# A change to a kernel

A Trainium2 kernel in raw Bass. Each change is traced through the code before it is run; then its result is given, and at the end why.

## The inputs

The reference program's inputs, by name, type and shape:

~~~text
x: float32 [32, 128, 144]
cond_1152: float32 [32, 144]
L0_cond_W_qkv: float32 [144, 432]
L0_cond_b_qkv: float32 [432]
L0_cond_W_proj: float32 [144, 144]
L0_cond_b_proj: float32 [144]
L0_cond_W_fc1: float32 [144, 576]
L0_cond_b_fc1: float32 [576]
L0_cond_W_fc2: float32 [576, 144]
L0_cond_b_fc2: float32 [144]
L0_cond_W_ada: float32 [144, 864]
L0_cond_b_ada: float32 [864]
L1_cond_w_adaln: float32 [144, 864]
L1_cond_b_adaln: float32 [864]
L1_cond_w_qkv: float32 [144, 432]
L1_cond_b_qkv: float32 [432]
L1_cond_w_proj: float32 [144, 144]
L1_cond_b_proj: float32 [144]
L1_cond_w_gate: float32 [144, 4]
L1_cond_w1: float32 [4, 144, 576]
L1_cond_b1: float32 [4, 576]
L1_cond_w2: float32 [4, 576, 144]
L1_cond_b2: float32 [4, 144]
L2_cond_ln1_w: float32 [144]
L2_cond_ln1_b: float32 [144]
L2_cond_wq: float32 [144, 144]
L2_cond_wk: float32 [144, 144]
L2_cond_wv: float32 [144, 144]
L2_cond_wo: float32 [144, 144]
L2_cond_wo_b: float32 [144]
L2_cond_ln2_w: float32 [144]
L2_cond_ln2_b: float32 [144]
L2_cond_fc1_w: float32 [144, 576]
L2_cond_fc1_b: float32 [576]
L2_cond_fc2_w: float32 [576, 144]
L2_cond_fc2_b: float32 [144]
L2_cond_ada_w: float32 [144, 864]
L2_cond_ada_b: float32 [864]
L3_cond_P: float32 [144, 64]
L3_cond_W: float32 [2016, 144]
L3_cond_b: float32 [2016]
~~~

## The kernel

This version passes the check below. Parts that the changes do not touch are left out, as marked.

~~~python
import numpy as np
import concourse.bass as bass
from concourse import mybir
from contextlib import ExitStack
F32 = mybir.dt.float32
F32R = mybir.dt.float32r
ALU = mybir.AluOpType
ACT = mybir.ActivationFunctionType
AX = mybir.AxisListType
NB, T, C = 32, 128, 144
NH, HD = 16, 9
LAYERS = 3
# ... lines 13 to 31 left out
NP = NB // 2
NL = NP + MT // 2
# ... lines 34 to 42 left out
def wait(eng, sem, value):
    if isinstance(value, int) and value <= 0:
        return
    eng.wait_ge(sem, value)
def cut(start, size):
    return slice(start, start + size) if isinstance(start, int) else bass.ds(start, size)
def program(nc, d, out, gates_dram, skew_dram):
    ctx = ExitStack()
    with ctx:
# ... lines 52 to 92 left out
        VAf = sb("VA", [128, 4 * NH * HP + 32])
        VA = VAf[:, 0:4 * NH * HP].rearrange("p (b h w) -> p b h w", b=4, h=NH)
# ... lines 95 to 156 left out
        s_st0, s_var, s_ln = sem("first_stats"), sem("variance_ready"), sem("rstd_steps")
        xh_ready, xt_done = sem("xh_ready"), sem("xt_done")
        hf_ready, hhi_ready, h_ready = sem("hf_ready"), sem("hhi_ready"), sem("h_ready")
        qkv_ps, qk_hi, qk_lo, v_ev, va_set = (sem("qkv_product"), sem("qk_high"), sem("qk_low"), sem("v_ready"), sem("va_set"))
        h3_set, va_zero = sem("h3_set"), sem("values_cleared")
        qk_turn, qk_rd, qk_dup, qt_set = sem("qk_turned"), sem("qk_ready"), sem("qk_doubled"), sem("qt_set")
        s1_done, max_done = sem("s1_done"), sem("max_done")
        mt_done, mrow = sem("max_transposed"), sem("max_row_written")
        s2_done, exp_done = sem("s2_done"), sem("exp_done")
        pv_done, ot_ev = sem("pv_done"), sem("ot_copied")
# ... lines 167 to 199 left out
        def n_h(l, mlp):
            return l * (NP + NM + 1) + mlp * (NP + 1)
# ... lines 202 to 209 left out
        def qkv_bank(pn, s):
            return PS[3 if pn % NP == 0 and s else 4]
        def turn_bank(pn, j):
# ... lines 213 to 222 left out
        def _(sp):
# ... lines 224 to 257 left out
            for l in range(LAYERS):
# ... lines 259 to 261 left out
                wait(sp, f2_done, n_unit(l) * MT)
# ... lines 263 to 267 left out
                def sp_step(b, u):
                    wait(sp, res_done, n_batch(l, 0) + b - 3)
                    sp.dma_start(gate[:, u, :], gates_dram[cut(b, 1), 2 * l * C:(2 * l + 1) * C]
                                 .broadcast_to([128, C])).then_inc(gate_ld[u], 16)
                def load_mlp_gate(m, par):
                    wait(sp, res_done, n_batch(l, 1) + MT * (m - 1) if m > 1 else n_batch(l, 0))
# ... lines 274 to 292 left out
                if l == 0:
                    sp.wait_ge(pv_done, NB)
# ... lines 295 to 313 left out
        def _(dve):
# ... lines 315 to 341 left out
            def first_stats(q):
                dve.wait_ge(ld_x[q], 16)
                for b in range(8 * q, 8 * q + 8):
                    V.bn_stats(st6[:, b:b + 1, :], xb(b)).then_inc(s_st0, 1)
            def columns(l, ps):
                dve.wait_ge(s_ct, 1 if l == 0 else LAYERS)
                V.tensor_copy(col0[:, l, :, :], ps[:, 0:128].rearrange("p (k n) -> p k n", k=4))
                V.tensor_copy(col1[:, l, :, :], ps[0:S3, 128:256].rearrange("p (k n) -> p k n", k=4)).then_inc(s_cev, 1)
# ... lines 350 to 420 left out
            def normalise(b, slot):
                mu, rs = mean[:, cut(b, 1)], rstd[:, cut(b, 1)]
                V.tensor_scalar(xh[:, slot, 0:C0], xb(b, 0, C0), mu, rs, ALU.subtract, ALU.mult)
                tail = xh[:, slot, C0:XW].rearrange("p (k c) -> p k c", k=3)[:, :, 0:C1 - 1]
                src = xb(b, C0, C).rearrange("p (o c) -> p o c", o=1).broadcast_to([128, 3, C1 - 1])
                V.tensor_scalar(tail, src, mu, rs, ALU.subtract, ALU.mult).then_inc(xh_ready, 1)
            def low_parts(par, n0, n1):
                V.tensor_tensor(hlo[:, par, n0:n1], hf[:, n0:n1], hhi[:, par, n0:n1].bitcast(F32), ALU.subtract)
                V.scalar_tensor_tensor(h3[0:S3, par, n0:n1], hshi[:, n0:n1].bitcast(F32), K[0:S3, K_MH:K_MH + 1], hs[:, n0:n1],
                                       ALU.mult, ALU.add).then_inc(h_ready, 1)
            def gated(y_ps, g, b):
                V.tensor_tensor(ytmp[:, b % 2, :], y_ps, g, ALU.mult).then_inc(y_read, 1)
            def added(ny, n, b):
                dve.wait_ge(y_read, ny + 1)
                V.tensor_tensor(xb(b), xb(b), ytmp[:, b % 2, :], ALU.add).then_inc(x_new, 1)
                dve.wait_ge(x_new, n + 1)
                dve.wait_ge(s_const, 1)
                V.bn_stats(st6[:, cut(b, 1), :], xb(b)).then_inc(res_done, 1)
            def attention(l):
                def h_second(P):
# ... lines 441 to 448 stand in the diff
                    last.then_inc(qk_lo, 1)
                def row_max(b, a):
                    dve.wait_ge(s1_done, 2 * (NB * l + b) + a + 1)
                    V.tensor_reduce(nmax.rearrange("p (s w) -> p s w", w=HP)[:, 2 * a:2 * a + 2, 3 * HD:3 * HD + G],
                                    PSA[:, :].rearrange("p (r g k) -> p r g k", r=2, g=G),
                                    AX.X, ALU.max, negate=True).then_inc(max_done, 1)
                def max_row(b, u):
                    dve.wait_ge(mt_done, NB * l + b + 1)
                    q = Q[:, u // 2, :, (u % 2) * 128:(u % 2) * 128 + 128]
                    V.tensor_tensor(q, q.bitcast(F32), PS[5][:, 0:128].rearrange("p (o n) -> p o n", o=1).broadcast_to([128, G, 128]),
                                    ALU.add).then_inc(mrow, 1)
                def back_heads(b):
                    rows = tail_bank(b)[:, 0:256].rearrange("p (s w) -> p s w", w=HP)[:, :, 0:2 * (HD + 1)]
                    return rows.rearrange("p s (j w) -> p s j w", j=2)
                def inverse_sums(b, u):
                    dve.wait_ge(otr_done, NB * l + b + 1)
                    V.reciprocal(rsum[:, u % 2, :].rearrange("p (s j) -> p s j", j=2), back_heads(b)[:, :, :, HD]).then_inc(rs_done, 1)
                def normalise_out(b, u):
                    dve.wait_ge(rs_done, NB * l + b + 1)
                    V.tensor_tensor(oq[:, u % 2, 0:C].rearrange("p (s j w) -> p s j w", j=2, w=HD),
                                    back_heads(b)[:, :, :, 0:HD],
                                    rsum[:, u % 2, :].rearrange("p (s j o) -> p s j o", j=2, o=1).broadcast_to([128, 8, 2, HD]),
# ... lines 471 to 477 stand in the diff
                        if dev:
                            deviation(*dev, k)
                    e, o = 2 * i, 2 * i + 1
# ... lines 481 to 490 stand in the diff
                    if at(2):
                        gated_at(e - 4, e % 4)
                    step(2)
                    if at(0):
                        row_max(e, 1)
                    if late:
                        late(1)
                    step(3)
                    if 0 <= o - 4 < NB:
# ... lines 500 to 512 stand in the diff
                        normalise((o + 4) % NB, o % 4)
                    step(7)
                    if at(0):
                        row_max(o, 0)
                    if late:
                        late(3)
                    step(8)
                    if 0 <= o - 4 < NB:
                        gated_at(o - 4, o % 4)
                    step(9)
                    if at(2):
                        update(e - 4)
                    step(10)
                    if at(0):
                        row_max(o, 1)
                    step(11)
                    if at(1):
                        inverse_sums(e - 2, e % 2)
                        normalise_out(e - 2, e % 2)
# ... lines 532 to 539 stand in the diff
                        dve.wait_ge(s_ln, 10 * rstd_part(*dev) + 10)
                def gated_at(b, u):
                    dve.wait_ge(y_done, NB * l + b + 1)
                    dve.wait_ge(gate_ld[u], 16 * (NB // 4 * l + b // 4 + 1))
# ... lines 544 to 550 stand in the diff
                    normalise_out(b + 1, 1)
                    if l != 1:
                        rows(2, 0)
                        ones()
                    gated_at(b + 1, 1)
                    update(b + 1)
                    inverse_sums(b + 2, 0)
                    normalise_out(b + 2, 0)
                    inverse_sums(b + 3, 1)
                    normalise_out(b + 3, 1)
                    gated_at(b + 2, 2)
                    update(b + 2)
                    gated_at(b + 3, 3)
                    low(1, 1)
                    update(b + 3)
                return pair, qk_low, h_second, passage
            def mlp(l, nxt):
                if nxt:
                    next_pair, next_low, next_second, next_passage = nxt
                def mlp_rows(m, par, part=range(MT)):
                    for s in part:
                        normalise(MT * m + s, MT * par + s)
                def mlp_low(m, par):
                    dve.wait_ge(hhi_ready, n_h(l, 1) + m + 1)
                    wait(dve, f1_done, n_f1(l) + FTOT[l] * (m - 1))
# ... lines 576 to 622 left out
                def exponent_start():
                    dve.wait_ge(sk_ld, 32)
                    dve.wait_ge(pv_done, 2 * NB)
# ... lines 626 to 673 left out
                def expert_sums(m, e, batches, gate_par=None, gr=None):
                    if l != 1 and batches[0] == 0:
                        wait(dve, res_done, n_batch(l, 1) + MT * m)
                        dve.wait_ge(m_gate[gate_par], 64 * (NM // 2 * l + gr + 1))
                    for s in batches:
                        n = (n_unit(l) + EXPERTS[l] * m + e) * MT + s
                        ps = PS[6 + s % 2][:, 0:C]
                        dve.wait_ge(f2_done, n + 1)
                        a = acc[:, s * C:(s + 1) * C]
                        if l != 1:
                            V.tensor_tensor(a, ps, mgate[:, gate_par, s * C:(s + 1) * C], ALU.mult).then_inc(acc_done, 1)
                        elif e == 0:
                            V.tensor_scalar(a, ps, cw[:, s * NE:s * NE + 1], None, ALU.mult).then_inc(acc_done, 1)
                        else:
                            V.scalar_tensor_tensor(a, ps, cw[:, s * NE + e:s * NE + e + 1], a, ALU.mult, ALU.add).then_inc(acc_done, 1)
# ... lines 689 to 720 left out
                def mlp_step(m, par):
# ... lines 722 to 746 left out
                    if not last:
# ... lines 748 to 751 left out
                        else:
                            normalise(0, 0)
                            normalise(1, 1)
# ... lines 755 to 757 left out
                    normalise(2, 2)
                    normalise(3, 3)
                    expert_sums(m, 2, range(1))
                    next_low(NP * (l + 1), 0)
                    expert_sums(m, 2, range(1, 2))
                    next_low(NP * (l + 1), 1)
# ... lines 764 to 770 left out
                def z_copy(q):
                    rows = slice((q // 4) * RD, (q // 4 + 1) * RD)
                    dve.wait_ge(z_ps, q + 1)
                    wait(dve, yy_ps, q - 1)
# ... lines 775 to 780 left out
                def dense_step(m, par):
# ... lines 782 to 789 left out
                    if m == 7 and nxt:
                        normalise(0, 0)
                        normalise(1, 1)
# ... lines 793 to 798 left out
                    if m == 7 and nxt:
                        normalise(2, 2)
                        normalise(3, 3)
# ... lines 802 to 815 left out
                    if turned:
                        rotated(m - 2)
                    if m == 2 and nxt:
                        qkv_split(l + 1)
                    if m == 5 and nxt:
                        deviations(l + 1, 0, 0)
                    if m == 7 and nxt:
                        next_low(NP * (l + 1), 0)
                        next_low(NP * (l + 1), 1)
                return mlp_rows, mlp_low, mlp_step if l == 1 else dense_step, mlp_out
            attentions = [attention(l) for l in range(LAYERS)]
            for l in range(LAYERS):
                pair, passage = attentions[l][0], attentions[l][3]
                rows, low, step, mlp_out = mlp(l, attentions[l + 1] if l + 1 < LAYERS else None)
                if l == 0:
                    constant_parts()
# ... lines 832 to 841 stand in the diff
                def ones():
                    V.memset(hm[64:65, HM_SLOT[0][4], :], 1.0)
                    dve.wait_ge(pv_done, NB * (l + 1))
                    V.memset(hm[64:65, HM_SLOT[0][9], :], 1.0).then_inc(hm_ones, 1)
                def late(s):
                    before(NM - 1, (NM - 1) % 2, (NM - 1) // 2, range(s, s + 1))
                for i in range(NP):
                    pair(i, late=late if l == 2 and i == 0 else None, dev=(l, 0, 1) if i == 1 else (l, 1, 0) if i == 11 else None)
                    if l == 0 and i == 0:
                        columns_rest()
                    if i in (3, 4, 5, 6):
                        mlp_split(l, i - 3)
                    if i >= NP - 2:
                        rows(1, 1, range(2 * (i - NP + 2), 2 * (i - NP + 3)))
                passage(rows, low, ones)
                for m in range(NM + (1, 0, 2)[l]):
                    step(m, m % 2)
                before = mlp_out
        @block.scalar
        def _(act):
# ... lines 862 to 870 left out
            def column_rows(l, ps):
                act.wait_ge(s_cps, l + 1)
                S.activation(crow[:, l, :], ps[:, 0:XW], ACT.Identity, bias=onec[:, 0:1]).then_inc(s_crow, 1)
# ... lines 874 to 889 left out
            def qkv_cast(l):
                wr, wr3 = raw(WQKV)
                act.wait_ge(ld_wq, 112 * (l + 1))
                wait(act, qkv_ps, NB * l)
# ... lines 894 to 906 left out
            def attention(l):
                def h_modulate(P):
                    act.wait_ge(xt_done, n_h(l, 0) + P + 1)
                    wait(act, h_ready, n_h(l, 0) + P)
                    n0, kind = 256 * (P == NP + 1), 2 * (P >= NP)
                    for s in range(2):
                        b = (2 * P + s) % NB
                        S.activation(hf[:, n0 + s * 128:n0 + (s + 1) * 128], PS[5][:, s * 128:(s + 1) * 128], ACT.Identity,
                                     scale=col0[:, l, kind + 1, b:b + 1], bias=col0[:, l, kind, b:b + 1])
                        last = S.activation(hs[:, n0 + s * 128:n0 + (s + 1) * 128], PS[5][0:S3, 256 + s * 128:256 + (s + 1) * 128],
                                            ACT.Identity, scale=col1[:, l, kind + 1, b:b + 1], bias=col1[:, l, kind, b:b + 1])
                    last.then_inc(hf_ready, 1)
                def h_high(P):
                    act.wait_ge(hf_ready, n_h(l, 0) + P + 1)
                    if P >= 2:
                        act.wait_ge(qkv_ps, 2 * (NP * l + min(P, NP) - 1))
                    else:
                        wait(act, f1_done, n_f1(l) - FTOT[l - 1] * (1 - P))
# ... lines 925 to 931 stand in the diff
                    if n < 2:
                        act.wait_ge(qt_set, 2)
                    if pn % NP == 0:
# ... lines 935 to 940 stand in the diff
                    n = 2 * pn + s
                    act.wait_ge(qk_hi, n + 1)
                    S.activation(qt_dup[s], qt[:, s, :, :, 0:HD].bitcast(F32), ACT.Copy).then_inc(qk_dup, 1)
                def qk_copy(pn, j):
                    s, n = j // 2, 4 * pn + j
                    act.wait_ge(qk_turn, n + 1)
                    wait(act, s2_done, 4 * (pn - 2) + 2 * s + 2)
                    S.activation((Q, KK)[j % 2][:, pn % 2, :, s * 128:(s + 1) * 128],
                                 turn_bank(pn, j)[:, :].rearrange("p (g n) -> p g n", g=G), ACT.Copy).then_inc(qk_rd, 1)
                def exps(b, u, a):
                    act.wait_ge(s2_done, 2 * (NB * l + b) + 2 - a)
                    if b == 0:
                        wait(act, f2_done, n_unit(l) * MT)
                    if l == 1 and b == 0:
                        act.wait_ge(sk_st, 64)
                    wait(act, pv_done, NB * l + b - 1)
                    S.activation(PT[:, u % 2, a, :], PSB[:, :], ACT.Exp, scale=float(HD) ** -0.5).then_inc(exp_done, 1)
                def out_copy(b, u):
                    n = NB * l + b
                    act.wait_ge(pv_done, n + 1)
                    wait(act, otr_done, n - 1)
                    S.activation(OTs[:, u % 2, :], PS[6][:, 0:256], ACT.Copy).then_inc(ot_ev, 1)
                def oT_copy(b, u):
                    n = NB * l + b
                    act.wait_ge(ot2_done, n + 1)
                    wait(act, y_done, n - 1)
                    S.activation(oT[:, u % 2, 0:128], tail_bank(b)[:, 0:128], ACT.Copy)
                    S.activation(oT[0:C1, u % 2, 128:256], tail_bank(b)[0:C1, 128:256], ACT.Copy).then_inc(oT_ev, 1)
                def pair(i, rest=None):
# ... lines 970 to 1017 stand in the diff
                    gelus(0, 0, 0, range(1))
                    oT_copy(b + 1, 1)
                    gelus(0, 0, 0, range(1, 2))
                    modulate(1, range(2))
                    out_copy(b + 3, 1)
                    oT_copy(b + 2, 0)
                    gelus(0, 0, 0, range(2, 4))
                    modulate(1, range(2, MT))
                    oT_copy(b + 3, 1)
                    cast(1, 1)
                return pair, h_modulate, h_high, qkv_high, qk_double, qk_copy, passage
            def mlp(l, nxt):
                if nxt:
                    next_pair, next_modulate, next_high, next_qkv_high, next_double, next_copy, next_passage = nxt
                def next_first():
                    for s in range(2):
                        next_qkv_high(NP * (l + 1), s)
                    next_double(NP * (l + 1), 0)
                    for j in range(2):
                        next_copy(NP * (l + 1), j)
                    next_modulate(1)
                gelu = ACT.Gelu if l == 2 else ACT.Gelu_apprx_tanh
                def mlp_modulate(m, part=range(MT)):
                    if part[0] == 0:
                        act.wait_ge(xt_done, n_h(l, 1) + m + 1)
                        wait(act, h_ready, n_h(l, 1) + m)
# ... lines 1044 to 1051 left out
                def mlp_cast_h(m, par):
                    act.wait_ge(hf_ready, n_h(l, 1) + m + 1)
                    wait(act, f1_done, n_f1(l) + FTOT[l] * (m - 1))
# ... lines 1055 to 1059 left out
                def gelus(m, par, e, part=None):
                    j0 = sum(FTILES[l][:e])
                    for j in range(j0, j0 + FTILES[l][e]) if part is None else part:
                        n = n_f1(l) + FTOT[l] * m + j
                        act.wait_ge(f1_done, n + 1)
                        if m:
                            wait(act, f2_done, (n_unit(l) + (4 * (m - 1) + 2 + e // 2 * 2 if l == 1 else m - 1)) * MT)
# ... lines 1067 to 1093 left out
                def x_copy(q):
                    act.wait_ge(t_ps, q + 1)
                    wait(act, z_ps, q - 1)
# ... lines 1097 to 1099 left out
                def zr_copy(q):
                    rows = slice((q // 4) * RD, (q // 4 + 1) * RD)
                    act.wait_ge(yy_ps, q + 1)
                    wait(act, o_ps, 2 * (q - 1))
# ... lines 1104 to 1139 left out
            attentions = [attention(l) for l in range(LAYERS)]
            qkv_cast(0)
            for l in range(LAYERS):
                pair = attentions[l][0]
                gelus, modulate, cast, step = mlp(l, attentions[l + 1] if l + 1 < LAYERS else None)
                if l == 0:
                    pair(-2)
                    pair(-1)
                for i in range(NP):
                    pair(i, rest=setup_rest if l == 0 and i == 0 else None)
                    if i in (2, 3, 4, 5):
                        mlp_cast(l, i - 2)
                attentions[l][6](gelus, modulate, cast)
                for m in range(NM + 2 * (l == LAYERS - 1)):
                    step(m, m % 2)
        @block.tensor
        def _(pe):
            mm = nc.tensor.matmul
            def column_products(l, ps):
                for src, s, first in ((AC0, sc0, True), (AC1, sc1, False)):
                    for kind in range(4):
                        last = mm(ps[kind * NB:(kind + 1) * NB, 0:XW], s[:, :], src[l][:, kind * XW:(kind + 1) * XW],
                                  start=first, stop=not first)
                last.then_inc(s_cps, 1)
            def columns_turn(l, ps):
                pe.wait_ge(s_crow, l + 1)
                nc.tensor.transpose(ps[:, 0:128], crow[:, l, 0:C0], ident)
                nc.tensor.transpose(ps[0:S3, 128:256], crow[:, l, C0:XW], ident).then_inc(s_ct, 1)
# ... lines 1168 to 1199 left out
            def attention(l):
                def turn(P, par):
                    pe.wait_ge(xh_ready, n_batch(l, 0) + 2 * P + (4 if P == NL - 1 else 2))
                    if P < 2:
                        wait(pe, hf_ready, n_h(l, 0) + P)
                    else:
                        pe.wait_ge(mrow, NB * l + 2 * P - 3)
                    for s in range(2):
                        slot = 2 * par + s
                        nc.tensor.transpose(PS[5][:, s * 128:(s + 1) * 128], xh[:, slot, 0:C0], ident)
                        last = nc.tensor.transpose(PS[5][0:S3, 256 + s * 128:256 + (s + 1) * 128], xh[:, slot, C0:XW], ident)
                    last.then_inc(xt_done, 1)
                def qkv_product(P, s):
                    pn = NP * l + P
                    pe.wait_ge(h_ready, n_h(l, 0) + P + 1)
                    if P:
                        pe.wait_ge(qk_rd, 4 * pn - 1 + 3 * s)
                    else:
                        wait(pe, qk_rd, 4 * pn)
                        pe.wait_ge(a_split, 2 * l + 2)
                        if l == 1 and s == 1:
                            pe.wait_ge(sk_ev, 2)
                    split_product(qkv_bank(pn, s)[:, 0:WC], (Ahi, Alo, AW3), slice(0, WC), P % 2, s * 128, 128,
                                  weights_moving=True).then_inc(qkv_ps, 1)
                def qk_turned(P, j):
# ... lines 1225 to 1230 stand in the diff
                        pe.wait_ge(mrow, NB * l + 2 * P) if P else pe.wait_ge(hf_ready, n_h(l, 0) + 2)
                    for g in range(G):
                        last = nc.tensor.transpose(turn_bank(pn, j)[:, g * 128:(g + 1) * 128],
                                                   qt[:, s, j % 2, 4 * g:4 * g + 4, :].rearrange("p h w -> p (h w)").bitcast(F32), ident)
                    last.then_inc(qk_turn, 1)
                def scores(b1, b2, a):
                    if b1 is not None:
                        wait(pe, max_done, 2 * (NB * l + b1) + a)
                    if b2 is not None:
                        pe.wait_ge(mrow, NB * l + b2 + 1)
                        wait(pe, exp_done, 2 * (NB * l + b2) + a)
                    for g in range(G):
                        for r in range(2):
                            if b1 is not None:
                                rows, q0, par = slice(HP * (2 * a + r), HP * (2 * a + r + 1)), (b1 % 2) * 128, b1 // 2 % 2
                                one = mm(PS[r][:, g * 128:(g + 1) * 128], Q[rows, par, g, q0:q0 + 128],
                                         KK[rows, par, g, q0:q0 + 128], start=True, stop=True)
                                if g == G - 1 and r == 1:
                                    one.then_inc(s1_done, 1)
                            if b2 is not None:
                                c = 1 - a
                                rows, q0, par = slice(HP * (2 * c + r), HP * (2 * c + r + 1)), (b2 % 2) * 128, b2 // 2 % 2
                                two = mm(PS[2 + r][:, g * 128:(g + 1) * 128], KK[rows, par, g, q0:q0 + 128],
                                         Q[rows, par, g, q0:q0 + 128], start=True, stop=True)
                                if g == G - 1 and r == 1:
                                    two.then_inc(s2_done, 1)
                def pv(b, u, a):
                    n = NB * l + b
                    if n == 0:
                        pe.wait_ge(s_gev, 1)
                    if a == 1:
                        wait(pe, ot_ev, n)
                        pe.wait_ge(v_ev, n + 1)
                    pe.wait_ge(exp_done, 2 * n + 2 - a)
                    for g in range(G):
                        for r in range(2):
                            p0, at = HP * (2 * (g % 2) + r), a * 128
                            last = mm(PS[6][p0:p0 + HP, at:at + 128], VA[:, u, G * g + 2 * a + r, :],
                                      PT[:, u % 2, a, (G * r + g) * 128:(G * r + g + 1) * 128], start=(g < 2), stop=(g >= 2))
                    if a == 0:
                        last.then_inc(pv_done, 1)
                def max_turn(b):
                    pe.wait_ge(max_done, 2 * (NB * l + b + 1))
                    if b % 2 == 0:
                        pe.wait_ge(qk_rd, 4 * (NP * l + b // 2 + 1))
                    else:
                        pe.wait_ge(hf_ready, n_h(l, 0) + b // 2 + 3)
                    nc.tensor.transpose(PS[5][:, 0:128], nmax, ident).then_inc(mt_done, 1)
                def out_back(b, u):
# ... lines 1280 to 1283 left out
                    else:
                        wait(pe, y_read, n_gated(l, 0) + min(b, NB - 2))
                    for a in range(2):
                        last = nc.tensor.transpose(tail_bank(b)[:, a * 128:(a + 1) * 128], OTs[:, u % 2, a * 128:(a + 1) * 128], ident)
                    last.then_inc(otr_done, 1)
                def out_turn(b, u):
                    pe.wait_ge(norm_done, NB * l + b + 1)
                    nc.tensor.transpose(tail_bank(b)[:, 0:128], oq[:, u % 2, 0:C0], ident)
                    nc.tensor.transpose(tail_bank(b)[0:C1, 128:256], oq[:, u % 2, C0:C + 1], ident).then_inc(ot2_done, 1)
                def project(b, u):
                    pe.wait_ge(oT_ev, NB * l + b + 1)
                    mm(tail_bank(b)[:, 0:C], oT[:, u % 2, 0:128], wp0[:, l % 2, :], start=True, stop=False)
                    mm(tail_bank(b)[:, 0:C], oT[:, u % 2, 128:256], wp1[:, l % 2, :], start=False, stop=True).then_inc(y_done, 1)
                def pair(i):
                    def at(lag):
                        return 0 <= i - lag < NB // 2
# ... lines 1300 to 1356 stand in the diff
                    scores(None, b + 3, 1)
                    turn_rows(1, 1)
                    out_back(b + 1, 1)
                    pe.wait_ge(m_split, 8 * (l + 1))
                    pe.wait_ge(h_ready, n_h(l, 0) + NL)
                    first(0, 0, 0, 0)
                    out_turn(b + 1, 1)
                    pv(b + 3, 3, 1)
                    first(0, 0, 0, 1)
                    project(b + 1, 1)
                    out_back(b + 2, 0)
                    pv(b + 3, 3, 0)
                    first(0, 0, 0, 2)
                    out_turn(b + 2, 0)
                    first(0, 0, 0, 3)
                    out_back(b + 3, 1)
                    project(b + 2, 0)
                    out_turn(b + 3, 1)
                    first(0, 0, 0, 4)
                    project(b + 3, 1)
                    if l != 1:
                        turn_rows(2, 0)
                return pair, turn, qkv_product, qk_turned, passage
            def mlp(l, nxt):
                if nxt:
                    next_pair, next_turn, next_product, next_qk, next_passage = nxt
                def turn_rows(m, par):
                    pe.wait_ge(xh_ready, n_batch(l, 1) + MT * (m + 1))
                    pe.wait_ge(hf_ready, n_h(l, 1) + m)
                    if m == 1:
                        pe.wait_ge(mrow, NB * (l + 1))
                        pe.wait_ge(qk_rd, 4 * NP * (l + 1))
# ... lines 1389 to 1393 left out
                def first(m, par, e, part=None):
                    j0 = sum(FTILES[l][:e])
                    for j in range(j0, j0 + FTILES[l][e]) if part is None else (j0 + part,):
                        n = n_f1(l) + FTOT[l] * m + j
                        wait(pe, gelu_done, n - 1)
# ... lines 1399 to 1432 left out
                def second(m, par, e, part=None):
                    t0 = (9 * e) // 2
                    pe.wait_ge(gelu_done, n_f1(l) + FTOT[l] * m + min(t0 + FT, FTOT[l]))
                    for s in range(MT) if part is None else (part,):
# ... lines 1437 to 1439 left out
                        wait(pe, acc_done, n - 1)
# ... lines 1441 to 1488 left out
                def x_turn(q):
                    pe.wait_ge(res_done, n_batch(l, 1) + MT * (q + 1))
                    wait(pe, o_ev, 2 * q)
# ... lines 1492 to 1554 left out
            attentions = [attention(l) for l in range(LAYERS)]
            for l in range(LAYERS):
                pair = attentions[l][0]
                first, turn_rows, step = mlp(l, attentions[l + 1] if l + 1 < LAYERS else None)
                if l == 0:
                    pair(-2)
                    pair(-1)
# ... lines 1562 to 1565 left out
                for i in range(NP):
                    if i == 0:
                        pe.wait_ge(va_zero, 2)
                        pe.wait_ge(va_set, 1 if l < 2 else 3)
                        wait(pe, gelu_done, n_f1(l))
                    if i == 1:
                        pe.wait_ge(ld_wp, 288 * (l + 1))
                        wait(pe, acc_done, n_unit(l) * MT)
                    pair(i)
# ... lines 1575 to 1579 left out
                attentions[l][4](first, turn_rows)
# ... lines 1581 to 1583 left out
                for m in range(NM + (1, 0, 2)[l]):
                    step(m, m % 2)
# ... lines 1586 to 1746 left out
        at = (e % 2) * 64
# ... lines 1748 to 1772 left out
~~~

## The check

Each version is built for the chip and then run in the instruction-level simulator with its race detector on. The run must end, and the outputs must be finite and agree with the reference within bounds. A version can fail by a data race, a semaphore race, a deadlock, NaN or inf, wrong values, a read of memory that it has not written, or a refusal by the build. The simulator fills memory that was never written with NaN and refuses most reads of bytes that still belong to an earlier tile.

## Change 1, to the kernel above

~~~diff
--- before.py
+++ after.py
@@ -441,8 +441,8 @@
                     dve.wait_ge(hhi_ready, n_h(l, 0) + P + 1)
                     n0 = 256 * (P == NP + 1)
                     low_parts(0 if P >= NP else P % 2, n0, n0 + 256)
-                def qk_low(pn, s):
-                    dve.wait_ge(v_ev, 2 * pn + s + 1)
+                def qk_low(pn, s, before_v=False):
+                    dve.wait_ge(qk_hi if before_v else v_ev, 2 * pn + s + 1)
                     ps = qkv_bank(pn, s)[:, 0:2 * C].rearrange("p (k h w) -> p k h w", k=2, h=NH)
                     for k, at in ((0, 2 * HD), (1, HD)):
                         last = V.tensor_tensor(qt[:, s, k, :, at:at + HD], ps[:, k], qt[:, s, k, :, 0:HD].bitcast(F32), ALU.subtract)
@@ -471,7 +471,7 @@
                                     ALU.mult).then_inc(norm_done, 1)
                 def update(b):
                     added(n_gated(l, 0) + b, n_batch(l, 0) + b, b)
-                def pair(i, dev=None, stats=None, late=None):
+                def pair(i, dev=None, late=None):
                     def at(lag):
                         return 0 <= i - lag < NB // 2
                     def step(k):
@@ -481,10 +481,10 @@
                     if at(0):
                         row_max(e, 0)
                     step(0)
-                    if 0 <= i + 1 < NL:
-                        h_second(i + 1)
-                    if stats:
-                        first_stats(stats)
+                    if i == 0 and l:
+                        h_second(1)
+                    if 0 <= o - 6 < NB:
+                        update(o - 6)
                     if late:
                         late(0)
                     step(1)
@@ -500,13 +500,13 @@
                         inverse_sums(o - 4, o % 2)
                         normalise_out(o - 4, o % 2)
                     step(4)
-                    if at(-1):
-                        qk_low(NP * l + i + 1, 0)
-                    step(5)
                     if at(0):
                         max_row(e, e % 4)
                     if late:
                         late(2)
+                    step(5)
+                    if at(-1):
+                        qk_low(NP * l + i + 1, 0, True)
                     step(6)
                     if 0 <= i + 2 < NL:
                         normalise((e + 4) % NB, e % 4)
@@ -532,8 +532,8 @@
                     step(12)
                     if at(0):
                         max_row(o, o % 4)
-                    if 0 <= o - 4 < NB:
-                        update(o - 4)
+                    if 0 <= i + 2 < NL:
+                        h_second(i + 2)
                     if at(-1):
                         qk_low(NP * l + i + 1, 1)
                     if dev:
@@ -544,7 +544,7 @@
                     gated(tail_bank(b)[:, 0:C], gate[:, u, :], b)
                 def passage(rows, low, ones):
                     b = NB - 4
-                    h_second(NL - 1)
+                    update(b - 1)
                     gated_at(b, 0)
                     update(b)
                     inverse_sums(b + 1, 1)
@@ -832,10 +832,13 @@
                     first_stats(0)
                     columns(0, PS[1])
                     deviations(0, 0, 0)
-                    pair(-2)
+                    normalise(0, 0)
+                    normalise(1, 1)
                     qkv_split(0)
                     dve.wait_ge(h3_set, 1)
-                    pair(-1, stats=1)
+                    attentions[0][2](0)
+                    first_stats(1)
+                    pair(-1)
                     V.memset(MW3[:, :].bitcast(F32), 0.0).then_inc(s_const, 1)
                     first_stats(2)
                     first_stats(3)
@@ -925,7 +928,7 @@
                     n0 = 256 * (P == NP + 1)
                     S.activation(hhi[:, 0 if P >= NP else P % 2, n0:n0 + 256], hf[:, n0:n0 + 256], ACT.Copy)
                     S.activation(hshi[:, n0:n0 + 256], hs[:, n0:n0 + 256], ACT.Copy).then_inc(hhi_ready, 1)
-                def qkv_high(pn, s):
+                def qkv_high(pn, s, with_v=True):
                     n, ps = 2 * pn + s, qkv_bank(pn, s)
                     act.wait_ge(qkv_ps, n + 1)
                     wait(act, qk_turn, 4 * pn - 2 + 2 * s if pn else 0)
@@ -935,6 +938,11 @@
                         act.wait_ge(va_zero, 1) if l < 2 else act.wait_ge(va_set, 2)
                     src = ps[:, 0:2 * C].rearrange("p (k h w) -> p k h w", k=2, h=NH)
                     S.activation(qt[:, s, :, :, 0:HD], src, ACT.Copy).then_inc(qk_hi, 1)
+                    if with_v:
+                        v_copy(pn, s)
+                def v_copy(pn, s):
+                    n, ps = 2 * pn + s, qkv_bank(pn, s)
+                    wait(act, pv_done, n - 3)
                     S.activation(V_heads(n % 4), ps[:, 2 * C:WC].rearrange("p (j h w) -> p j h w", j=2, h=8), ACT.Copy)\
                         .then_inc(v_ev, 1)
                 def qk_double(pn, s):
@@ -970,48 +978,51 @@
                     def at(lag):
                         return 0 <= i - lag < NB // 2
                     e, o, pn = 2 * i, 2 * i + 1, NP * l + i
-                    last = 0 <= o - 2 < NB
-                    if 0 <= i + 1 < NL:
-                        h_high(i + 1)
-                    if at(0):
+                    if i == 0 and l:
+                        h_high(1)
                         qk_double(pn, 1)
                     if rest:
                         rest()
-                    if at(2):
-                        oT_copy(e - 4, e % 2)
-                    if last:
+                    if 0 <= o - 2 < NB:
                         exps(o - 2, o % 2, 1)
                     if at(0):
                         qk_copy(pn, 2)
+                        qk_copy(pn, 3)
+                    if 0 <= o - 4 < NB:
+                        out_copy(o - 4, o % 2)
+                    if at(-1):
+                        qkv_high(pn + 1, 0, False)
+                    if 0 <= o - 2 < NB:
+                        exps(o - 2, o % 2, 0)
+                    if at(-1):
+                        qk_double(pn + 1, 0)
+                    if 0 <= o - 4 < NB:
+                        oT_copy(o - 4, o % 2)
+                    if at(-1):
+                        act.wait_ge(qk_lo, 2 * (pn + 1) + 1)
+                        v_copy(pn + 1, 0)
                     if at(1):
                         out_copy(e - 2, e % 2)
                     if at(0):
-                        qk_copy(pn, 3)
-                    if at(-1):
-                        qkv_high(pn + 1, 0)
-                        qk_double(pn + 1, 0)
-                    if last:
-                        exps(o - 2, o % 2, 0)
-                    if 0 <= o - 4 < NB:
-                        oT_copy(o - 4, o % 2)
+                        exps(e, e % 2, 1)
                     if at(-1):
                         qk_copy(pn + 1, 0)
-                    if at(0):
-                        exps(e, e % 2, 1)
+                    if 0 <= i + 2 < NL:
+                        h_modulate(i + 2)
+                        h_high(i + 2)
                     if at(-1):
                         qk_copy(pn + 1, 1)
-                    if 0 <= i + 2 < NL:
-                        h_modulate(i + 2)
-                    if last:
-                        out_copy(o - 2, o % 2)
                     if at(0):
                         exps(e, e % 2, 0)
                     if at(-1):
                         qkv_high(pn + 1, 1)
+                    if at(1):
+                        oT_copy(e - 2, e % 2)
+                    if at(-1):
+                        qk_double(pn + 1, 1)
                 def passage(gelus, modulate, cast):
                     b = NB - 4
-                    h_high(NL - 1)
-                    oT_copy(b, 0)
+                    out_copy(b + 1, 1)
                     exps(b + 3, 1, 1)
                     out_copy(b + 2, 0)
                     exps(b + 3, 1, 0)
@@ -1225,6 +1236,8 @@
                     pn, s = NP * l + P, j // 2
                     pe.wait_ge(qk_lo, 2 * pn + s + 1)
                     pe.wait_ge(qk_dup, 2 * pn + s + 1)
+                    if j == 0:
+                        pe.wait_ge(v_ev, 2 * pn + 1)
                     if j == 1 or j == 2:
                         pe.wait_ge(qk_rd, 4 * pn + j)
                     elif j == 3:
@@ -1300,57 +1313,55 @@
                     e, o = 2 * i, 2 * i + 1
                     now = at(0)
                     before = 0 <= o - 2 < NB
-                    if at(1):
-                        pv(e - 2, (e - 2) % 4, 1)
-                    if at(2):
-                        out_turn(e - 4, e % 2)
                     if now:
                         pe.wait_ge(qk_rd, 4 * (NP * l + i) + 2)
                     scores(e if now else None, o - 2 if before else None, 0)
-                    if at(1):
-                        pv(e - 2, (e - 2) % 4, 0)
-                    if now:
-                        qk_turned(i, 2)
                     if at(2):
                         project(e - 4, e % 2)
                     if now:
+                        qk_turned(i, 2)
                         qk_turned(i, 3)
                     scores(e if now else None, o - 2 if before else None, 1)
                     if at(-1):
                         qkv_product(i + 1, 0)
                     if 0 <= o - 4 < NB:
                         out_back(o - 4, o % 2)
+                    if at(1):
+                        pv(e - 2, (e - 2) % 4, 1)
+                    if now:
+                        max_turn(e)
+                    if at(1):
+                        pv(e - 2, (e - 2) % 4, 0)
+                    if 0 <= o - 4 < NB:
+                        out_turn(o - 4, o % 2)
+                    if now:
+                        pe.wait_ge(qk_rd, 4 * (NP * l + i + 1))
+                        scores(o, e, 0)
+                    if at(-1):
+                        qk_turned(i + 1, 0)
+                    if 0 <= o - 4 < NB:
+                        project(o - 4, o % 2)
+                    if 0 <= i + 2 < NL:
+                        turn(i + 2, i % 2)
                     if before:
                         pv(o - 2, (o - 2) % 4, 1)
                     if now:
-                        max_turn(e)
-                    if 0 <= o - 4 < NB:
-                        out_turn(o - 4, o % 2)
-                    if at(-1):
-                        qk_turned(i + 1, 0)
-                    if now:
-                        pe.wait_ge(qk_rd, 4 * (NP * l + i + 1))
-                        scores(o, e, 0)
-                    if 0 <= o - 4 < NB:
-                        project(o - 4, o % 2)
-                    if at(-1):
-                        qk_turned(i + 1, 1)
-                    if 0 <= i + 2 < NL:
-                        turn(i + 2, i % 2)
-                    if now:
                         scores(o, e, 1)
-                    if before:
-                        pv(o - 2, (o - 2) % 4, 0)
                     if at(1):
                         out_back(e - 2, e % 2)
                     if at(-1):
-                        qkv_product(i + 1, 1)
+                        qk_turned(i + 1, 1)
+                    if before:
+                        pv(o - 2, (o - 2) % 4, 0)
                     if now:
                         max_turn(o)
+                    if at(-1):
+                        qkv_product(i + 1, 1)
+                    if at(1):
+                        out_turn(e - 2, e % 2)
                 def passage(first, turn_rows):
                     b = NB - 4
                     pv(b + 2, 2, 1)
-                    out_turn(b, 0)
                     scores(None, b + 3, 0)
                     pv(b + 2, 2, 0)
                     project(b, 0)
~~~

### Trace

1. Diff, in order.
- `qk_low` gains `before_v`: it waits on `qk_hi` instead of `v_ev`. It reads the qkv bank and writes `qt`.
- DVE `pair`: `stats` is dropped. `h_second(i+1)` at the start becomes `h_second(i+2)` at the end, with `h_second(1)` at i=0 for l>0. `update(o-4)` becomes `update(o-6)` in the next pair. `qk_low(.,0)` moves behind `max_row(e)`.
- DVE `passage`: `h_second(NL-1)` becomes `update(b-1)`. DVE start: `pair(-2)` becomes two `normalise` calls, then `h_second(0)` and `first_stats(1)`.
- ACT: `v_copy` is split out with a `pv_done` wait, and `pair` and `passage` are reordered.
- PE: `qk_turned` j=0 waits on `v_ev`; `pair` is reordered; `out_turn(b,0)` leaves `passage`.

2. Early `qk_low` for s=0. Does DVE read PS[4] beside ACT on that bank? DVE waits `qk_hi >= 2pn+1`, so the high copy has finished. ACT then runs `exps` on `PSB` and `qk_double`, which works on `qt`, and `oT_copy` on a tail bank whose number is left out. `act.wait_ge(qk_lo, 2 * (pn + 1) + 1)` holds the V copy until DVE has finished. For s=1 the default still waits on `v_ev`.

3. PE may overwrite the bank with the turn of j=0. Formerly `qk_lo` implied `v_ev`; for s=0 that no longer holds. The new `pe.wait_ge(v_ev, 2 * pn + 1)` restores it. j=1 follows through `qk_rd 4pn+1`. j=2 needs `qk_lo 2pn+2`, which itself follows `v_ev 2pn+2`.

4. VA slot reuse. Batch n writes slot n%4, last read by `pv` of n-4. `wait(act, pv_done, n - 3)` is exactly that count. In pair 5 of layer 0, `v_copy(6,0)` has n=12 and waits for 9, meaning `pv(8)`. PE issues `pv(8)` in that pair after `out_back(7)`. `pv(8,.,1)` needs `ot_ev 8`, supplied by `out_copy(7)`, which ACT issues earlier. `v_copy(6,1)` has n=13 and waits for 10, meaning `pv(9,.,0)`, ahead of `qkv_product(6,1)` on PE. First trips n=0..3 give values of zero or less and are skipped. Calls from `next_first` use `with_v` and ask for 29 or 30 of the 32 already counted for l=0.

5. Cycle search in pair i=5 (e=10, o=11).
- PE `scores(10,9,0)` feeds ACT `exps(9,1)`.
- `project(6)` uses `oT_copy(6)` from the end of pair 4.
- Turns 2 and 3 feed the two `qk_copy` calls.
- `qkv_product(6,0)` needs `qk_rd 23`, copy (5,2), and `h_ready 7`, from `h_second(6)` at the end of pair 4.
- `out_back(7)` waits for `y_read 7`, the gating of batch 6. DVE does that after step 1, following `project(6)`.

6. Does the middle of that pair close a ring? `max_turn(10)` feeds `max_row(10)`, which precedes `qk_low(6,0)` on DVE. PE asks `mrow 11` in `scores(11,10,0)`, then `qk_lo` in `qk_turned(6,0)`: the same order. ACT supplies `v_copy` after `qk_lo` and `pv(8)`, both already issued. `turn(7)` needs `xh_ready 16`, from normalising batches 14 and 15 around step 6. `pv(9,.,1)` needs `out_copy(8)`, which stands before `exps(10,1)` on ACT. No edge points backwards.

7. End of that pair. `scores(11,10,1)` needs `max_done 23`, from `row_max(11,0)` after step 7, and `exp_done 21`, from `exps(10,1)`. `out_back(8)` needs the gating of 7 at step 8, after `project(7)`. `qk_turned(6,1)` needs copy (6,0), before `h_modulate(7)` on ACT. `max_turn(11)` needs `hf_ready 8`, from that modulation. DVE then does `inverse_sums(8)`, `max_row(11)` and `h_second(7)`. `out_turn(8)` and `oT_copy(8)` follow normalisation. The waits stay acyclic.

8. Early `h_high(P)`, single-buffered `hshi`. Could it overwrite a row that DVE still reads? `h_modulate(P)` on the same queue first waits for `h_ready` P, the completion of `low_parts(P-1)`. `hhi` slot P%2 is guarded by `qkv_ps 2(P-1)`, counting both products of P-2. P=16 and P=17 ask 30, covering product 14, the last user of slot 0. `h_high` waits for `hf_ready` before reading `hf`.

9. xh slots. `normalise(e+4)` overwrites what `turn(i)` read. DVE ended pair i-1 with `h_second(i+1)`, whose `hhi_ready i+2` implies `turn(i+1)` completed. In pair 0 of later layers, `h_second(1)` gives the same at step 0.

10. PS[5] order: `qk_turned(i,3)` waits for `mrow` 2i, `max_turn(e)` for `qk_rd 4(i+1)`, `turn(i+2)` for `mrow` 2i+1, and `max_turn(o)` for `hf_ready` i+3. Each occupant is read before the next one writes.

11. Updates and `ytmp`. Pair i runs `update(2i-5)`, then `update(2i-4)`, so counts remain consecutive. `update(o-6)` reads `ytmp[1]` before `gated_at(o-4)` overwrites it, and `added` waits on `x_new`, so that read has finished. Pair 15 updates 25 and 26 and gates 27; passage starts with 27, then 28. SP asks for batch b only `res_done` b-3: for 27 that is update 23, done earlier. The i=11 deviation has updates through 17 before its own `update(18)`, beyond a half of 16.

12. Startup. `attentions[0][2]` is `h_second` in `return pair, qk_low, h_second, passage`. The old `pair(-2)` printed work was batches 0 and 1, now explicit. ACT `pair(-2)` performs `h_modulate(0)` and `h_high(0)`, feeding `h_second(0)`. `pair(-1)` normalises 2 and 3 into slots 2 and 3, and `h_second(1)` finishes it. ACT does `h_high(1)` and `qk_double(0,1)` there. Later layers reach those through `if i == 0 and l`; neither is missed or doubled.

13. Passage. ACT pair 15 copies 27 and 28, so `out_copy(29)` opens passage and supplies `ot_ev 30` for `pv(30)`. It needs `otr_done 28`, met by `out_back(27)`. `out_turn(28)` and `oT_copy(28)` ran at the end of pair 15, so `project(28)` proceeds. `h_second(17)` ran too, giving PE its `h_ready` NL.

14. Unseen: `turn_bank`, `tail_bank`, four lines of `out_back`, and the setup column work. They are unchanged by the diff, but leave some bank placement unconfirmed.

15. Forecast: every moved producer still precedes its consumer, and no printed fault appears. The riskiest new access is DVE reading PS[4] before the V copy. It is closed by ACT's `qk_lo` wait on one side and PE's `v_ev` wait on the other. A pass is expected, with unseen bank choices the residual risk.

Verdict before the run: it passes the check (chance of passing: 83 in 100).

### Result

The version passed the check. It also gave the right result on a Trainium2 chip.

## Why change 1 passed

A near version failed with a data race:

~~~text
RaceCondition: Single-core race (core 0)
WRITE(VA) without proper synchronization with prior op READ(VA) which is PE instruction #187, but this WRITE is only synchronized with PE instructions through #186.
Prior Instruction I-9528 :  PE Matmult wait:S[exp_done]>=1 out=[dt.float32@PS6_set+128:[[512, 32], [1, 128]]] in=[dt.float32@BIG_set+1024:[[14856, 128], [1, 128]], dt.float32@VA_set+64:[[2080, 128], [1, 32]]] start_tensor_calc=True stop_tensor_calc=False tile_size=(128, 32) tile_position=(0, 0) 
[cut]
~~~

From that version to this one (the hunks that bear on the fault; 3 others are left out):

~~~diff
--- before.py
+++ after.py
@@ -929,5 +929,5 @@
                     S.activation(hhi[:, 0 if P >= NP else P % 2, n0:n0 + 256], hf[:, n0:n0 + 256], ACT.Copy)
                     S.activation(hshi[:, n0:n0 + 256], hs[:, n0:n0 + 256], ACT.Copy).then_inc(hhi_ready, 1)
-                def qkv_high(pn, s):
+                def qkv_high(pn, s, with_v=True):
                     n, ps = 2 * pn + s, qkv_bank(pn, s)
                     act.wait_ge(qkv_ps, n + 1)
@@ -939,4 +939,9 @@
                     src = ps[:, 0:2 * C].rearrange("p (k h w) -> p k h w", k=2, h=NH)
                     S.activation(qt[:, s, :, :, 0:HD], src, ACT.Copy).then_inc(qk_hi, 1)
+                    if with_v:
+                        v_copy(pn, s)
+                def v_copy(pn, s):
+                    n, ps = 2 * pn + s, qkv_bank(pn, s)
+                    wait(act, pv_done, n - 3)
                     S.activation(V_heads(n % 4), ps[:, 2 * C:WC].rearrange("p (j h w) -> p j h w", j=2, h=8), ACT.Copy)\
                         .then_inc(v_ev, 1)
@@ -987,5 +992,5 @@
                         out_copy(o - 4, o % 2)
                     if at(-1):
-                        qkv_high(pn + 1, 0)
+                        qkv_high(pn + 1, 0, False)
                     if 0 <= o - 2 < NB:
                         exps(o - 2, o % 2, 0)
@@ -994,4 +999,7 @@
                     if 0 <= o - 4 < NB:
                         oT_copy(o - 4, o % 2)
+                    if at(-1):
+                        act.wait_ge(qk_lo, 2 * (pn + 1) + 1)
+                        v_copy(pn + 1, 0)
                     if at(1):
                         out_copy(e - 2, e % 2)
~~~

The place most likely to break is the reuse of a `VA` slot. Batch n writes `V_heads(n % 4)`, which `pv` of batch n-4 read.

In the kernel before the change, PE issued both halves of `pv(e - 2, ...)` ahead of `qkv_product(i + 1, 0)`. The V copy's `act.wait_ge(qkv_ps, n + 1)` therefore covered those reads, since the Trainium skill's TensorE page has matmuls complete in program order. The change moves that `pv` behind the product. What holds now is `wait(act, pv_done, n - 3)` in `v_copy`: `pv_done` rises on the last matmul of the a=0 half, so n-3 counts batch n-4.

The near version lacks this wait. Its message names a matmul with `exp_done>=1`, which is `pv(0, 0, 1)` by `2 * n + 2 - a`; the `VA_set+64` and `PS6_set+128` offsets fit a=1, g=0, r=0. The write is likely the V copy of batch 4 in pair 1. #186 is likely the end of `qkv_product(2, 0)`, issued just before.

Deferring that copy lets DVE go on after `qk_hi`; the `qk_lo` wait on ACT and the `v_ev` wait on PE restore the order on the bank. The deciding rule, a write must wait for the slot's last read, comes from the code and the message.

The trace in hindsight. Step 4 decided it: it takes the slot n%4, its reader n-4 and the count n-3, and the recount agrees (n=12 waits for 9, which is `pv(8)`). The closing step ranks the early PS[4] read as riskiest, whereas the near run broke on `VA`, which step 4 had already closed.

Step 11 is loose: in pair 11 `step(0)` runs ahead of `update(17)`, so the deviation's first part has updates through 16 only, which still covers batches 0 to 15. Step 3 takes the bank that j=0 overwrites from `turn_bank`, and step 10 does the same for PS[5]; that body is left out. Step 11's "a half of 16" rests on `deviation`, also left out. Step 13's and step 8's last P values need `MT`, not printed.

The pass settles the doubt of step 14 about bank placement for the simulator; the stated chip result is a separate run.

To carry over. When a reorder moves the readers of a rotating buffer behind the matmul whose semaphore gated the next writer, recount what that semaphore still covers and look for a wait on the readers' own completion.
